# A change to a kernel

A Trainium2 kernel in Tile. Each change is traced through the code before it is run; then its result is given, and at the end why.

## The inputs

From the reference program:

~~~python
kernel_name = 'mk_flamingo_gated_d1_seqx_r4_e6a9f2'
~~~

The reference program's inputs, by name, type and shape:

~~~text
x: float32 [4, 512, 256]
ctx_1024: float32 [4, 1024, 256]
g_xattn: float32 [1]
g_ffn: float32 [1]
L0_xattn_cos: float32 [1024, 32]
L0_xattn_sin: float32 [1024, 32]
L0_xattn_ln_lat_g: float32 [256]
L0_xattn_ln_lat_b: float32 [256]
L0_xattn_ln_ctx_g: float32 [256]
L0_xattn_ln_ctx_b: float32 [256]
L0_xattn_Wq: float32 [256, 1024]
L0_xattn_Wkv: float32 [256, 2048]
L0_xattn_Wo: float32 [1024, 256]
L0_xattn_bo: float32 [256]
L0_ffn_w1: float32 [4, 256, 1024]
L0_ffn_b1: float32 [4, 1024]
L0_ffn_w2: float32 [4, 1024, 256]
L0_ffn_b2: float32 [4, 256]
L0_ffn_wr: float32 [256, 4]
L0_ffn_br: float32 [4]
~~~

## The kernel

This version passes the check below.

~~~python
import math
from contextlib import ExitStack
import concourse.bass as bass
import concourse.tile as tile
from concourse import bass_utils, mybir
from concourse.masks import make_identity
from concourse._compat import with_exitstack
F32 = mybir.dt.float32
F16 = mybir.dt.float16
BF16 = mybir.dt.bfloat16
I32 = mybir.dt.int32
AF = mybir.ActivationFunctionType
ALU = mybir.AluOpType
AX = mybir.AxisListType
WS = 64.0
IWS = 1.0 / WS
PS = 128.0
PMAX = math.exp(11.0) * PS
PMIN = math.exp(-11.0) * PS
EPS = 1e-5
LAG = 2
LO_POOL = ()
@with_exitstack
def kernel_body(
    ctx: ExitStack,
    tc: tile.TileContext,
    x, cx, g_x, g_f, cos, sin, lg, lb, cg, cb, Wq, Wkv, Wo, bo,
    w1, b1, w2, b2, wr, br, out,
):
    nc = tc.nc
    B, N, D = x.shape
    S = cx.shape[1]
    E, _, H = w1.shape
    NT = N // 128
    ST = S // 128
    KT = D // 128
    HT = H // 128
    NTOT = B * NT
    const = ctx.enter_context(tc.tile_pool(name="const", bufs=1))
    big = ctx.enter_context(tc.tile_pool(name="big", bufs=1))
    dram = ctx.enter_context(tc.tile_pool(name="dram", bufs=1, space=bass.MemoryType.DRAM))
    ps_s = ctx.enter_context(tc.tile_pool(name="ps_s", bufs=2, space=bass.MemoryType.PSUM))
    ps_v = ctx.enter_context(tc.tile_pool(name="ps_v", bufs=2, space=bass.MemoryType.PSUM))
    ps_j = ctx.enter_context(tc.tile_pool(name="ps_j", bufs=2, space=bass.MemoryType.PSUM))
    early_cm = tc.tile_pool(name="early", bufs=1)
    early = early_cm.__enter__()
    V = nc.vector
    A = nc.scalar
    G = nc.gpsimd
    PE = nc.tensor
    ident = const.tile([128, 128], F32, name="ident")
    make_identity(nc, ident)
    ident16 = const.tile([128, 128], F16, name="ident16")
    V.tensor_copy(ident16, ident)
    lnps = const.tile([128, 1], F32, name="lnps")
    G.memset(lnps, math.log(PS))
    def mm3(ps, pairs, first=True, last=True):
        n = len(pairs)
        for i, (sh, sl, mh, ml) in enumerate(pairs):
            PE.matmul(ps, sh, mh, start=(first and i == 0), stop=False)
            PE.matmul(ps, sh, ml, start=False, stop=False)
            PE.matmul(ps, sl, mh, start=False, stop=(last and i == n - 1))
    def split_w(dst_hi, dst_lo, src):
        A.activation(dst_hi, src, AF.Copy, scale=WS)
        V.scalar_tensor_tensor(dst_lo, src, WS, dst_hi, ALU.mult, ALU.subtract)
    def col_load(src, n, name):
        t = const.tile([128, n], F32, name=name)
        nc.sync.dma_start(t, src.rearrange("(t p) -> p t", p=128))
        return t
    def ln_load(b):
        ct = []
        for h in range(2):
            t = early.tile([128, 4, D], F32, tag="st", name=f"ctx_{b}_{h}", bufs=2)
            nc.sync.dma_start(t, cx[b, 512 * h:512 * (h + 1)].rearrange("(t p) d -> p t d", p=128))
            ct.append(t)
        xt = big.tile([128, NT, D], F32, tag="x1", name=f"x1_{b}", bufs=2)
        nc.sync.dma_start(xt, x[b].rearrange("(t p) d -> p t d", p=128))
        return ct, xt
    def row_stats(srcs, nm, nx):
        n = len(srcs)
        mv = const.tile([128, ST + NT, 2], F32, tag="mv", name=f"mv_{nm}", bufs=2)
        st = const.tile([128, ST + NT, 6], F32, tag="bst", name=f"bst_{nm}", bufs=2)
        rs = const.tile([128, ST + NT], F32, tag="rs", name=f"rs_{nm}", bufs=2)
        mr = const.tile([128, ST + NT], F32, tag="mr", name=f"mr_{nm}", bufs=2)
        for i, src in enumerate(srcs):
            V.bn_stats(st[:, i, :], src)
            V.bn_aggr(mv[:, i, :], st[:, i, :])
        if n > nx:
            V.tensor_scalar(rs[:, :n - nx], mv[:, :n - nx, 1], EPS, None, ALU.add)
        if nx:
            V.tensor_scalar(rs[:, n - nx:n], mv[:, n - nx:n, 1], 1.0 + EPS, EPS * EPS, ALU.mult, ALU.add)
        A.activation(rs[:, :n], rs[:, :n], AF.Sqrt)
        V.reciprocal(rs[:, :n], rs[:, :n])
        V.scalar_tensor_tensor(mr[:, :n], mv[:, :n, 0], -1.0, rs[:, :n], ALU.mult, ALU.mult)
        return rs, mr
    def norm_row(dst, src, rs, mr, i):
        A.activation(dst, src, AF.Identity, bias=mr[:, i:i + 1], scale=rs[:, i:i + 1])
    def ln_stats(b, ct, xt):
        srcs = [ct[i // 4][:, i % 4, :] for i in range(ST)] + [xt[:, i, :] for i in range(NT)]
        return row_stats(srcs, f"l{b}", NT)
    def ln_transpose(src, gcol, bcol, dst_hi, dst_lo, nm):
        for k in range(KT):
            p = ps_j.tile([128, 512], F32, tag="pj", name=f"lnp_{nm}_{k}")
            for i in range(4):
                PE.transpose(p[:, 128 * i:128 * (i + 1)], src[:, i, 128 * k:128 * (k + 1)], ident)
            t = early.tile([128, 512], F32, tag="T2", name=f"lnt_{nm}_{k}")
            A.activation(t, p, AF.Identity, bias=bcol[:, k:k + 1], scale=gcol[:, k:k + 1])
            A.activation(dst_hi[:, k, :], t, AF.Copy)
            G.tensor_tensor(dst_lo[:, k, :], t, dst_hi[:, k, :], op=ALU.subtract)
    def new_T(b):
        c = early.tile([128, 2, KT, S], F16, tag="ctxT", name=f"ctxT_{b}", bufs=2)
        xt = early.tile([128, 2, KT, N], F16, tag="xT", name=f"xT_{b}")
        return c, xt
    def ln_ctx_T(b, h, ct, rm, cT):
        for i in range(4):
            norm_row(ct[:, i, :], ct[:, i, :], *rm, 4 * h + i)
        ln_transpose(ct, cgc, cbc, cT[:, 0, :, 512 * h:512 * (h + 1)],
                     cT[:, 1, :, 512 * h:512 * (h + 1)], f"c{b}_{h}")
    def ln_x_T(b, xt, rm, xT):
        xn = early.tile([128, 4, D], F32, tag="st", name=f"xn_{b}", bufs=2)
        for i in range(NT):
            norm_row(xn[:, i, :], xt[:, i, :], *rm, ST + i)
        ln_transpose(xn, lgc, lbc, xT[:, 0], xT[:, 1], f"x{b}")
    def add_bo(xt):
        for i in range(NT):
            G.tensor_tensor(xt[:, i, :], xt[:, i, :], bob, op=ALU.add)
    ct0, x0 = ln_load(0)
    cgc = col_load(cg, KT, "cgc")
    cbc = col_load(cb, KT, "cbc")
    lgc = col_load(lg, KT, "lgc")
    lbc = col_load(lb, KT, "lbc")
    rm0 = ln_stats(0, ct0, x0)
    wk_t = early.tile([128, 2, KT, 2, 512], F16, tag="wk", name="wk_t")
    wq_t = early.tile([128, 2, KT, 1024], F16, tag="wq", name="wq_t")
    wv_t = early.tile([128, 2, KT, 1024], F16, tag="wv", name="wv_t")
    wo_t = big.tile([128, 2, 8, D], F16, tag="wo", name="wo_t")
    cT, xT = new_T(0)
    for h in range(2):
        ln_ctx_T(0, h, ct0[h], rm0, cT)
    ln_x_T(0, x0, rm0, xT)
    for k in range(KT):
        s = early.tile([128, 1024], F32, tag="st", name=f"wks{k}", bufs=2)
        nc.sync.dma_start(s, Wkv[128 * k:128 * (k + 1), 0:1024])
        sv = s.rearrange("p (h c d) -> p h c d", c=2, d=32)
        for c in range(2):
            split_w(wk_t[:, 0, k, c, :].rearrange("p (h d) -> p h d", d=32),
                    wk_t[:, 1, k, c, :].rearrange("p (h d) -> p h d", d=32), sv[:, :, c, :])
    CS = early.tile([128, 2, S], F32, tag="CS", name="CS")
    for i, src in enumerate((cos, sin)):
        s = early.tile([128, ST, 4, 32], F32, tag="st", name=f"cs{i}", bufs=2)
        for r in range(4):
            nc.sync.dma_start(s[:, :, r, :], src.rearrange("(t p) d -> p t d", p=128))
        for h in range(2):
            p = ps_j.tile([128, 512], F32, tag="pj", name=f"csp{i}_{h}")
            for t in range(4):
                PE.transpose(p[:, 128 * t:128 * (t + 1)],
                             s[:, 4 * h + t].rearrange("p r d -> p (r d)"), ident)
            A.activation(CS[:, i, 512 * h:512 * (h + 1)], p, AF.Copy, scale=IWS)
    for wt, src, c0 in ((wq_t, Wq, 0), (wv_t, Wkv, 1024)):
        for k in range(KT):
            s = early.tile([128, 1024], F32, tag="st", name=f"wqs{c0}_{k}", bufs=2)
            nc.sync.dma_start(s, src[128 * k:128 * (k + 1), c0:c0 + 1024])
            split_w(wt[:, 0, k, :], wt[:, 1, k, :], s)
    tg = const.tile([128, 4], F32, name="tg")
    nc.sync.dma_start(tg[:, 0:1], g_x.unsqueeze(0).broadcast_to([128, 1]))
    nc.sync.dma_start(tg[:, 1:2], g_f.unsqueeze(0).broadcast_to([128, 1]))
    A.activation(tg[:, 0:2], tg[:, 0:2], AF.Tanh)
    V.tensor_scalar(tg[:, 2:4], tg[:, 0:2], IWS, None, ALU.mult)
    bob = const.tile([128, D], F32, name="bob")
    nc.sync.dma_start(bob, bo.unsqueeze(0).broadcast_to([128, D]))
    V.tensor_scalar(bob, bob, tg[:, 0:1], None, ALU.mult)
    ones16 = const.tile([128, 128], F16, name="ones16")
    G.memset(ones16, 1.0)
    upper16 = const.tile([128, 128], F16, name="upper16")
    G.affine_select(upper16, ones16, pattern=[[1, 128]], compare_op=ALU.is_gt, fill=0.0,
                    base=0, channel_multiplier=-1)
    ones32 = const.tile([128, 128], F32, name="ones32")
    G.memset(ones32, 1.0)
    tokid = const.tile([128, NTOT + 1], I32, name="tokid")
    G.iota(tokid, pattern=[[128, NTOT + 1]], base=0, channel_multiplier=1)
    NTA, NTB = (B - 1) * NT * 2 + E - 1, NT * 2 + E - 1
    tilno = const.tile([128, NTA], F32, name="tilno")
    G.iota(tilno, pattern=[[1, NTA]], base=0, channel_multiplier=0, allow_small_or_imprecise_dtypes=True)
    wr_s = const.tile([128, KT, E], F32, name="wr_s")
    wr_t = const.tile([128, 2, KT, E], F16, name="wr_t")
    nc.sync.dma_start(wr_s, wr.rearrange("(k p) e -> p k e", p=128))
    split_w(wr_t[:, 0], wr_t[:, 1], wr_s)
    brb = const.tile([128, E], F32, name="brb")
    nc.sync.dma_start(brb, br.unsqueeze(0).broadcast_to([128, E]))
    b1c = const.tile([128, E * HT], F32, name="b1c")
    nc.sync.dma_start(b1c, b1.rearrange("e (t p) -> p (e t)", p=128))
    gb1 = const.tile([128, E * HT], F32, name="gb1")
    A.activation(gb1, b1c, AF.Gelu)
    b2s = const.tile([E, D], F32, name="b2s")
    nc.sync.dma_start(b2s, b2)
    def load_wo():
        for k in range(2):
            s = early.tile([128, 4, D], F32, tag="st", name=f"wos_{k}", bufs=2)
            nc.sync.dma_start(s, Wo[512 * k:512 * (k + 1), :].rearrange("(t p) d -> p t d", p=128))
            split_w(wo_t[:, 0, 4 * k:4 * k + 4, :], wo_t[:, 1, 4 * k:4 * k + 4, :], s)
    w1s = [dram.tile([128, 2, KT, H], F16, name=f"w1s_{e}") for e in range(E)]
    w2s = [dram.tile([128, 2, HT, D], F16, name=f"w2s_{e}") for e in range(E)]
    cacc = const.tile([128, D], F32, name="cacc")
    G.memset(cacc, 0.0)
    csum = const.tile([128, D], F32, name="csum")
    def w_chunk(e, which, k):
        def f():
            nm = f"w{which}c_{e}_{k}"
            s = early.tile([128, 1024], F32, tag="st", name=nm, bufs=2)
            hl = early.tile([128, 2, 1024], F16, tag="hl", name=nm + "s", bufs=1)
            if which == 1:
                nc.sync.dma_start(s, w1[e, 128 * k:128 * (k + 1), :])
                split_w(hl[:, 0], hl[:, 1], s)
                nc.sync.dma_start(w1s[e][:, :, k, :], hl)
            else:
                s3 = s.rearrange("p (t d) -> p t d", d=D)
                nc.sync.dma_start(s3, w2[e, 512 * k:512 * (k + 1), :].rearrange("(t p) d -> p t d", p=128))
                split_w(hl[:, 0], hl[:, 1], s)
                nc.sync.dma_start(w2s[e][:, :, 4 * k:4 * k + 4, :].rearrange("p a t d -> p a (t d)"), hl)
                for t in range(4):
                    c = e * HT + 4 * k + t
                    V.scalar_tensor_tensor(cacc, s3[:, t, :], gb1[:, c:c + 1], cacc, ALU.mult, ALU.add)
        return f
    w_chunks = [w_chunk(e, w, k) for e in range(E) for w in (1, 2) for k in range(2)]
    def c_sum():
        pc = ps_j.tile([128, D], F32, tag="pj", name="pc")
        PE.matmul(pc, ones32, cacc, start=True, stop=False)
        PE.matmul(pc, ones32[0:E, :], b2s, start=False, stop=True)
        V.tensor_scalar(csum, pc, tg[:, 1:2], 0.5, ALU.mult, ALU.mult)
    class Unit:
        pass
    def proj_groups(b, g, cT, xT):
        u = Unit()
        u.X = big.tile([128, 4, S], F16, tag="X", name=f"X_{b}_{g}", bufs=2)
        vv = big.tile([128, ST * (260 + 256)], F16, tag="V", name=f"V_{b}_{g}", bufs=2)
        u.V = vv[:, :ST * 260].rearrange("p (s h d) -> p s h d", h=4, d=65)
        u.VL = vv[:, ST * 260:].rearrange("p (s d) -> p s d", d=256)
        u.QD = big.tile([128, 4, N], F16, tag="QD", name=f"QD_{b}_{g}", bufs=2)
        u.QL = big.tile([128, 2, N], F16, tag="QL", name=f"QL_{b}_{g}", bufs=2)
        nm = f"{b}_{g}"
        G.memset(u.V[:, :, :, 64:65], 1.0)
        R = early.tile([128, 4, S], F16, tag="R", name=f"R_{nm}")
        QN = early.tile([128, 2, N], F16, tag="QN", name=f"QN_{nm}")
        T = {}
        groups = []
        def k_group(h, c):
            def f():
                sl = slice(512 * h, 512 * (h + 1))
                p = ps_j.tile([128, 512], F32, tag="pj", name=f"kp_{nm}_{h}_{c}")
                mm3(p, [(wk_t[:, 0, k, c, 128 * g:128 * (g + 1)], wk_t[:, 1, k, c, 128 * g:128 * (g + 1)],
                         cT[:, 0, k, sl], cT[:, 1, k, sl]) for k in range(KT)])
                if c == 0:
                    T[0] = early.tile([128, 512], F32, tag="T1", name=f"T1_{nm}_{h}", bufs=2)
                    T[1] = early.tile([128, 512], F32, tag="T3", name=f"T3_{nm}_{h}", bufs=2)
                    V.tensor_tensor(T[0], p, CS[:, 0, sl], op=ALU.mult)
                    V.tensor_tensor(T[1], p, CS[:, 1, sl], op=ALU.mult)
                else:
                    t2 = early.tile([128, 512], F32, tag="T2", name=f"T2_{nm}_{h}")
                    t4 = early.tile([128, 512], F32, tag="T4", name=f"T4_{nm}_{h}")
                    V.tensor_tensor(t2, p, CS[:, 1, sl], op=ALU.mult)
                    V.tensor_tensor(t4, p, CS[:, 0, sl], op=ALU.mult)
                    G.tensor_tensor(T[0], T[0], t2, op=ALU.subtract)
                    G.tensor_tensor(T[1], T[1], t4, op=ALU.add)
                    for i in range(2):
                        A.activation(R[:, i, sl], T[i], AF.Copy)
                        G.tensor_tensor(R[:, 2 + i, sl], T[i], R[:, i, sl], op=ALU.subtract)
                    if h == 1:
                        for j in range(4):
                            for i in range(4):
                                r0 = 32 * (i if j % 2 == 0 else (i + 2) % 4)
                                nc.sync.dma_start(u.X[r0:r0 + 32, j, :], R[32 * j:32 * j + 32, i, :])
            return f
        def q_group(pr):
            def f():
                c0 = 256 * g + 128 * pr
                p = ps_j.tile([128, 512], F32, tag="pj", name=f"qp_{nm}_{pr}")
                mm3(p, [(wq_t[:, 0, k, c0:c0 + 128], wq_t[:, 1, k, c0:c0 + 128],
                         xT[:, 0, k, :], xT[:, 1, k, :]) for k in range(KT)])
                A.activation(QN[:, pr, :], p, AF.Copy, scale=IWS)
                V.scalar_tensor_tensor(u.QL[:, pr, :], p, IWS, QN[:, pr, :], ALU.mult, ALU.subtract)
                if pr == 1:
                    for o in range(2):
                        for r in range(2):
                            nc.sync.dma_start(
                                u.QD[64 * r:64 * r + 64].rearrange("p (a o) n -> p o a n", o=2)[:, o],
                                QN[64 * o:64 * o + 64])
            return f
        def v_group(sp):
            def f():
                p = ps_j.tile([128, 2, 256], F32, tag="pj", name=f"vp_{nm}_{sp}")
                for i in range(2):
                    st = 2 * sp + i
                    ss = slice(128 * st, 128 * (st + 1))
                    mm3(p[:, i, :], [(cT[:, 0, k, ss], cT[:, 1, k, ss],
                                      wv_t[:, 0, k, 256 * g:256 * (g + 1)], wv_t[:, 1, k, 256 * g:256 * (g + 1)])
                                     for k in range(KT)])
                vh = u.V[:, 2 * sp:2 * sp + 2, :, 0:64]
                p4 = p.rearrange("p a (h d) -> p a h d", d=64)
                A.activation(vh, p4, AF.Copy, scale=IWS)
                V.scalar_tensor_tensor(
                    u.VL[:, 2 * sp:2 * sp + 2, :].rearrange("p a (h d) -> p a h d", d=64),
                    p4, IWS, vh, ALU.mult, ALU.subtract)
            return f
        for h in range(2):
            for c in range(2):
                groups.append(k_group(h, c))
        for pr in range(2):
            groups.append(q_group(pr))
        for sp in range(4):
            groups.append(v_group(sp))
        return u, groups
    def score_slot(u, pr, kt, nm):
        s = ps_s.tile([128, 2, N], F32, tag="S", name=f"s_{nm}")
        ks = slice(128 * kt, 128 * (kt + 1))
        for j in range(2):
            PE.matmul(s[:, j, :], u.X[:, 2 * pr + j, ks], u.QD[:, 2 * pr + j, :], start=True, stop=False)
        for j in range(2):
            PE.matmul(s[:, j, :], u.X[64 * j:64 * j + 64, 2 * pr + j, ks],
                      u.QL[64 * j:64 * j + 64, pr, :], start=False, stop=True)
        e = big.tile([128, 2, N], F32, tag="e", name=f"e_{nm}", bufs=4)
        A.activation(e, s, AF.Exp, bias=lnps, scale=0.125)
        V.tensor_scalar(e, e, PMAX, PMIN, ALU.min, ALU.max)
        eh = e.bitcast(BF16).rearrange("p j (n t) -> p j n t", t=2)[:, :, :, 1]
        lo = big.tile([128, 2, N], F16, tag="lo", name=f"lo_{nm}", bufs=4)
        (G if (8 * pr + kt) in LO_POOL else V).tensor_tensor(lo, e, eh, op=ALU.subtract)
        return eh, lo
    def pv_slot(u, pr, kt, eh, lo, pv):
        for j in range(2):
            h = 2 * pr + j
            vh = u.V[:, kt, h, :]
            vl = u.VL[:, kt, 64 * h:64 * h + 64]
            for n in range(NT):
                nn = slice(128 * n, 128 * (n + 1))
                PE.matmul(pv[j][:, n, :], eh[:, j, nn], vh, start=(kt == 0 and n == 0), stop=False)
                PE.matmul(pv[j][:, n, 0:64], eh[:, j, nn], vl, start=False, stop=False)
                PE.matmul(pv[j][:, n, :], lo[:, j, nn], vh, start=False,
                          stop=(kt == ST - 1 and n == NT - 1))
    def o_finish(b, g, pr, pv, oT):
        nm = f"{b}_{g}_{pr}"
        O = big.tile([128, NT, 2, 64], F32, tag="O", name=f"O_{nm}", bufs=2)
        for j in range(2):
            rc = big.tile([128, NT, 1], F32, tag="rc", name=f"rc_{nm}_{j}", bufs=4)
            V.reciprocal(rc, pv[j][:, :, 64:65])
            V.tensor_tensor(O[:, :, j, :], pv[j][:, :, 0:64], rc.broadcast_to([128, NT, 64]), op=ALU.mult)
        p = ps_j.tile([128, 512], F32, tag="pj", name=f"op_{nm}")
        for n in range(NT):
            PE.transpose(p[:, 128 * n:128 * (n + 1)], O[:, n].rearrange("p j d -> p (j d)"), ident)
        c = 2 * g + pr
        A.activation(oT[0][:, c, :], p, AF.Copy)
        V.tensor_tensor(oT[1][:, c, :], p, oT[0][:, c, :], op=ALU.subtract)
    def wo_groups(b, oT, xt):
        def grp(np_):
            def f():
                p = ps_j.tile([128, 2, 256], F32, tag="pj", name=f"wop_{b}_{np_}")
                for i in range(2):
                    nn = slice(128 * (2 * np_ + i), 128 * (2 * np_ + i + 1))
                    mm3(p[:, i, :], [(oT[0][:, k, nn], oT[1][:, k, nn], wo_t[:, 0, k, :], wo_t[:, 1, k, :])
                                     for k in range(8)])
                xs = xt[:, 2 * np_:2 * np_ + 2, :]
                V.scalar_tensor_tensor(xs, p, tg[:, 2:3], xs, ALU.mult, ALU.add)
            return f
        return [grp(0), grp(1)]
    class Seg:
        def __init__(self, nm, b0, b1, ntl):
            self.nm, self.b0, self.b1, self.ntl = nm, b0, b1, ntl
            self.nt = (b1 - b0) * NT
            self.rows = self.nt * 128
            self.xs = dram.tile([self.rows + 128, 2 * D], F16, name=f"xs_{nm}")
            self.acc = dram.tile([self.rows + 128, D], F32, name=f"acc_{nm}")
            self.tab = dram.tile([ntl * 128, 2], I32, name=f"tab_{nm}")
            self.lgt = const.tile([128, E, self.nt], F32, name=f"lgt_{nm}")
        def init(self):
            z = const.tile([128, D], F32, tag="zero", name=f"z_{self.nm}")
            G.memset(z, 0.0)
            nc.sync.dma_start(self.acc[self.rows:self.rows + 128, :], z)
            nc.sync.dma_start(self.xs[self.rows:self.rows + 128, :], z.bitcast(F16))
            t0 = const.tile([128, self.ntl, 2], I32, name=f"t0_{self.nm}")
            G.memset(t0, 0)
            G.tensor_copy(t0[:, :, 0], tokid[:, self.nt:self.nt + 1].broadcast_to([128, self.ntl]))
            nc.sync.dma_start(self.tab.rearrange("(j p) c -> p j c", p=128), t0)
    segA = Seg("A", 0, B - 1, NTA)
    segB = Seg("B", B - 1, B, NTB)
    def ln2(b, xt):
        seg = segA if b < segA.b1 else segB
        i0 = (b - seg.b0) * NT
        nc.sync.dma_start(seg.acc[i0 * 128:(i0 + NT) * 128, :].rearrange("(t p) d -> p t d", p=128), xt)
        rs, mr = row_stats([xt[:, i, :] for i in range(NT)], f"n{b}", 0)
        xn = big.tile([128, NT, D], F32, tag="e", name=f"xn2_{b}", bufs=4)
        for i in range(NT):
            norm_row(xn[:, i, :], xt[:, i, :], rs, mr, i)
        hl = big.tile([128, NT, 2, D], F16, tag="e", name=f"xhl_{b}", bufs=4)
        A.activation(hl[:, :, 0, :], xn, AF.Copy)
        G.tensor_tensor(hl[:, :, 1, :], xn, hl[:, :, 0, :], op=ALU.subtract)
        nc.sync.dma_start(seg.xs[i0 * 128:(i0 + NT) * 128, :].rearrange("(t p) c -> p t c", p=128),
                          hl.rearrange("p t a d -> p t (a d)"))
        for i in range(NT):
            p = ps_j.tile([128, 2, KT, 128], F16, tag="pj", name=f"x2p_{b}_{i}")
            xt2 = big.tile([128, 2, KT, 128], F16, tag="lo", name=f"xt2_{b}_{i}", bufs=4)
            for a in range(2):
                for k in range(KT):
                    PE.transpose(p[:, a, k, :], hl[:, i, a, 128 * k:128 * (k + 1)], ident16)
            A.activation(xt2, p, AF.Copy)
            pl = ps_j.tile([128, E], F32, tag="pj", name=f"pl_{b}_{i}")
            mm3(pl, [(xt2[:, 0, k, :], xt2[:, 1, k, :], wr_t[:, 0, k, :], wr_t[:, 1, k, :])
                     for k in range(KT)])
            V.scalar_tensor_tensor(seg.lgt[:, :, i0 + i], pl, IWS, brb, ALU.mult, ALU.add)
    def route(seg):
        nm, n, lgt, ntl = seg.nm, seg.nt, seg.lgt, seg.ntl
        def sm(shape, name, dt=F32):
            return const.tile(shape, dt, name=f"{name}_{nm}")
        rank = sm([128, E, n], "rank")
        cmp = sm([128, n], "cmp")
        V.memset(rank, 0.0)
        for i in range(E):
            for j in range(i + 1, E):
                V.tensor_tensor(cmp, lgt[:, i, :], lgt[:, j, :], op=ALU.is_ge)
                V.tensor_tensor(rank[:, j, :], rank[:, j, :], cmp, op=ALU.add)
                V.scalar_tensor_tensor(rank[:, i, :], rank[:, i, :], 1.0, cmp, ALU.add, ALU.subtract)
        sel = sm([128, E, n], "sel")
        V.tensor_scalar(sel, rank, 2.0, None, ALU.is_lt)
        sel16 = sm([128, E, n], "sel16", F16)
        V.tensor_copy(sel16, sel)
        gate = sm([128, E, n], "gate")
        gm = sm([128, n], "gm")
        V.tensor_tensor(gm, lgt[:, 0, :], lgt[:, 1, :], op=ALU.max)
        for e in range(2, E):
            V.tensor_tensor(gm, gm, lgt[:, e, :], op=ALU.max)
        V.tensor_tensor(gate, lgt, gm.unsqueeze(1).broadcast_to([128, E, n]), op=ALU.subtract)
        A.activation(gate, gate, AF.Exp)
        V.tensor_tensor(gate, gate, sel, op=ALU.mult)
        V.tensor_tensor(gm, gate[:, 0, :], gate[:, 1, :], op=ALU.add)
        for e in range(2, E):
            V.tensor_tensor(gm, gm, gate[:, e, :], op=ALU.add)
        V.reciprocal(gm, gm)
        V.tensor_scalar(gm, gm, tg[:, 3:4], None, ALU.mult)
        V.tensor_tensor(gate, gate, gm.unsqueeze(1).broadcast_to([128, E, n]), op=ALU.mult)
        pp = ps_j.tile([128, 2, E, n], F32, tag="pj", name=f"pp_{nm}")
        PE.matmul(pp[:, 0], upper16, sel16, start=True, stop=True)
        PE.matmul(pp[:, 1], ones16, sel16, start=True, stop=True)
        pt = sm([128, 2, E, n], "pt")
        V.tensor_copy(pt, pp)
        off = sm([128, E, n + 1], "off")
        V.memset(off[:, :, 0:1], 0.0)
        for i in range(n):
            V.tensor_tensor(off[:, :, i + 1], off[:, :, i], pt[:, 1, :, i], op=ALU.add)
        thr = sm([128, E, n], "thr")
        V.tensor_scalar(thr, tilno[:, 0:n].unsqueeze(1).broadcast_to([128, E, n]), 128.0, None, ALU.mult)
        V.tensor_tensor(thr, thr, off[:, :, n:n + 1].broadcast_to([128, E, n]), op=ALU.is_lt)
        cum = sm([128, E + 1], "cum")
        V.memset(cum[:, 0:1], 0.0)
        V.tensor_reduce(cum[:, 1:E + 1], thr, op=ALU.add, axis=AX.X)
        for e in range(1, E):
            V.tensor_tensor(cum[:, e + 1:e + 2], cum[:, e + 1:e + 2], cum[:, e:e + 1], op=ALU.add)
        pos = sm([128, E, n], "pos")
        V.tensor_tensor(pos, pt[:, 0], off[:, :, 0:n], op=ALU.add)
        V.scalar_tensor_tensor(pos, cum[:, 0:E].unsqueeze(2).broadcast_to([128, E, n]), 128.0, pos,
                               ALU.mult, ALU.add)
        V.tensor_tensor(pos, pos, sel, op=ALU.mult)
        fst = sm([128, E, n], "fst")
        seen = sm([128, n], "seen")
        V.tensor_copy(fst[:, 0, :], sel[:, 0, :])
        V.tensor_copy(seen, sel[:, 0, :])
        for e in range(1, E):
            V.tensor_tensor(fst[:, e, :], sel[:, e, :], seen, op=ALU.is_gt)
            if e < E - 1:
                V.tensor_tensor(seen, seen, sel[:, e, :], op=ALU.max)
        two = sm([128, 2, 2, n], "two")
        tmp = sm([128, E, n], "tmp")
        for q, src in enumerate((pos, gate)):
            V.tensor_tensor(tmp, src, fst, op=ALU.mult)
            V.tensor_reduce(two[:, q, 0, :], tmp.rearrange("p e n -> p n e"), op=ALU.add, axis=AX.X)
            V.tensor_tensor(tmp, src, tmp, op=ALU.subtract)
            V.tensor_reduce(two[:, q, 1, :], tmp.rearrange("p e n -> p n e"), op=ALU.add, axis=AX.X)
        idx = sm([128, 2, n], "idx", I32)
        V.tensor_copy(idx, two[:, 0])
        dat = sm([128, 2, n, 2], "dat", I32)
        for q in range(2):
            V.tensor_copy(dat[:, q, :, 0], tokid[:, 0:n])
            V.tensor_copy(dat[:, q, :, 1].bitcast(F32), two[:, 1, q, :])
        for i in range(n):
            for q in range(2):
                G.indirect_dma_start(seg.tab, bass.IndirectOffsetOnAxis(ap=idx[:, q, i:i + 1], axis=0),
                                     dat[:, q, i, :], None)
        seg.slot = sm([128, ntl, 2], "slot", I32)
        nc.sync.dma_start(seg.slot, seg.tab.rearrange("(j p) c -> p j c", p=128))
        ej = sm([128, ntl], "ej")
        ec = sm([128, ntl], "ec")
        V.tensor_scalar(ej, tilno[:, 0:ntl], cum[:, 1:2], None, ALU.is_ge)
        for e in range(2, E):
            V.scalar_tensor_tensor(ej, tilno[:, 0:ntl], cum[:, e:e + 1], ej, ALU.is_ge, ALU.add)
        seg.eji = sm([128, ntl], "eji", I32)
        V.tensor_copy(seg.eji, ej)
        seg.hb = sm([128, ntl, HT], "b1x")
        seg.gb = sm([128, ntl, HT], "gbx")
        bt = sm([128, ntl, HT], "btx")
        for dst, src in ((seg.hb, b1c), (seg.gb, gb1)):
            for e in range(E):
                V.tensor_scalar(ec, ej, float(e), None, ALU.is_equal)
                eb = ec.unsqueeze(2).broadcast_to([128, ntl, HT])
                sb = src[:, e * HT:(e + 1) * HT].unsqueeze(1).broadcast_to([128, ntl, HT])
                if e == 0:
                    V.tensor_tensor(dst, eb, sb, op=ALU.mult)
                else:
                    V.tensor_tensor(bt, eb, sb, op=ALU.mult)
                    V.tensor_tensor(dst, dst, bt, op=ALU.add)
        seg.ngb = bt
        V.tensor_scalar(seg.ngb, seg.gb, -1.0, None, ALU.mult)
    def expert_tile(seg, j, late, w1a, w2a):
        nm = f"{seg.nm}{j}"
        xg = late.tile([128, 2, KT, 128], F16, tag="xg", name=f"xg_{nm}", bufs=2)
        G.indirect_dma_start(xg.rearrange("p a k d -> p (a k d)"), None, seg.xs,
                             bass.IndirectOffsetOnAxis(ap=seg.slot[:, j, 0:1], axis=0))
        r = nc.values_load(seg.eji[0:1, j:j + 1], engines=[mybir.EngineType.DVE], min_val=0, max_val=E - 1,
                           skip_runtime_bounds_check_because="a count of E - 1 comparisons")
        w1t = big.tile([128, 2, KT, H], F16, tag="X", name=f"w1t_{nm}", bufs=2)
        w2t = big.tile([128, 2, HT, D], F16, tag="V", name=f"w2t_{nm}", bufs=2)
        V.tensor_copy(w1t.rearrange("p a k h -> p (a k h)"),
                      w1a[:, bass.ds(r, 1), :].rearrange("p e f -> p (e f)"))
        p = ps_j.tile([128, 2, KT, 128], F16, tag="pj", name=f"xgp_{nm}")
        for a in range(2):
            for k in range(KT):
                PE.transpose(p[:, a, k, :], xg[:, a, k, :], ident16)
        xT_ = late.tile([128, 2, KT, 128], F16, tag="xgT", name=f"xgT_{nm}", bufs=2)
        A.activation(xT_, p, AF.Copy)
        hp = ps_s.tile([128, HT, 128], F32, tag="S", name=f"hp_{nm}")
        g_ = late.tile([128, HT, 128], F32, tag="g", name=f"g_{nm}", bufs=2)
        hh = late.tile([128, HT, 128], F16, tag="hh", name=f"hh_{nm}", bufs=2)
        hl = late.tile([128, HT, 128], F16, tag="hl", name=f"hl_{nm}", bufs=2)
        for t in range(HT):
            tt = slice(128 * t, 128 * (t + 1))
            mm3(hp[:, t, :], [(w1t[:, 0, k, tt], w1t[:, 1, k, tt], xT_[:, 0, k, :], xT_[:, 1, k, :])
                              for k in range(KT)])
            A.activation(g_[:, t, :], hp[:, t, :], AF.Gelu, bias=seg.hb[:, j, t:t + 1], scale=IWS)
            A.activation(hh[:, t, :], g_[:, t, :], AF.Identity, bias=seg.ngb[:, j, t:t + 1])
            V.scalar_tensor_tensor(hl[:, t, :], g_[:, t, :], seg.gb[:, j, t:t + 1], hh[:, t, :],
                                   ALU.subtract, ALU.subtract)
        V.tensor_copy(w2t.rearrange("p a t d -> p (a t d)"),
                      w2a[:, bass.ds(r, 1), :].rearrange("p e f -> p (e f)"))
        def fin():
            yp = ps_v.tile([128, D], F32, tag="pv", name=f"yp_{nm}")
            mm3(yp, [(hh[:, t, :], hl[:, t, :], w2t[:, 0, t, :], w2t[:, 1, t, :]) for t in range(HT)])
            y = late.tile([128, D], F32, tag="y", name=f"y_{nm}", bufs=2)
            V.scalar_tensor_tensor(y, yp, seg.slot[:, j, 1:2].bitcast(F32), csum, ALU.mult, ALU.add)
            G.indirect_dma_start(seg.acc, bass.IndirectOffsetOnAxis(ap=seg.slot[:, j, 0:1], axis=0),
                                 y, None, compute_op=ALU.add)
        return fin
    units = [(b, g) for b in range(B) for g in range(4)]
    u_cur, gr = proj_groups(0, 0, cT, xT)
    for f in gr:
        f()
    load_wo()
    add_bo(x0)
    segA.init()
    segB.init()
    pend = []
    oT = None
    wo_prev = []
    xts = {0: x0}
    ln_ = {}
    nT = None
    for ui, (b, g) in enumerate(units):
        if g == 0:
            oT = (big.tile([128, 8, N], F16, tag="oth", name=f"oth_{b}"),
                  big.tile([128, 8, N], F16, tag="otl", name=f"otl_{b}"))
        nxt = units[ui + 1] if ui + 1 < len(units) else None
        extra = []
        if g == 0 and wo_prev:
            extra += wo_prev
            wo_prev = []
        u_next = None
        if nxt is not None:
            if nxt[1] == 0:
                cT, xT = nT
            u_next, gr = proj_groups(nxt[0], nxt[1], cT, xT)
            extra += gr
        if g == 1 and b + 1 < B:
            def l0(b=b):
                ln_["ct"], xts[b + 1] = ln_load(b + 1)
                ln_["rm"] = ln_stats(b + 1, ln_["ct"], xts[b + 1])
            extra.append(l0)
        if g == 2 and b + 1 < B:
            nT = new_T(b + 1)
            def mk(h, b=b, nT=nT):
                return lambda: ln_ctx_T(b + 1, h, ln_["ct"][h], ln_["rm"], nT[0])
            def lx(b=b, nT=nT):
                ln_x_T(b + 1, xts[b + 1], ln_["rm"], nT[1])
                add_bo(xts[b + 1])
            extra += [mk(0), mk(1), lx]
        if g in (0, 3) and ui > 0:
            for _ in range(3):
                if w_chunks:
                    extra.append(w_chunks.pop(0))
        if ui == 13:
            extra.insert(2, lambda: route(segA))
            extra.append(c_sum)
        ei = 0
        for sl in range(16):
            pr, kt = sl // 8, sl % 8
            nm = f"{b}_{g}_{pr}_{kt}"
            eh, lo = score_slot(u_cur, pr, kt, nm)
            while len(pend) >= LAG:
                pend.pop(0)()
            if kt == 0:
                pv = [ps_v.tile([128, NT, 65], F32, tag="pv", name=f"pv_{nm}_{j}") for j in range(2)]
            def do_pv(u=u_cur, pr=pr, kt=kt, eh=eh, lo=lo, pv=pv, b=b, g=g, oT=oT):
                pv_slot(u, pr, kt, eh, lo, pv)
                if kt == ST - 1:
                    o_finish(b, g, pr, pv, oT)
            pend.append(do_pv)
            want = math.ceil(len(extra) * min(1.0, max(0, sl + 1 - LAG) / (14.0 - LAG)))
            while ei < want:
                extra[ei]()
                ei += 1
        if g == 3:
            wo_prev = wo_groups(b, oT, xts[b]) + [lambda b=b: ln2(b, xts[b])]
        u_cur = u_next
    assert not w_chunks
    early_cm.__exit__(None, None, None)
    late = ctx.enter_context(tc.tile_pool(name="late", bufs=1))
    w1a = late.tile([128, E, 2 * KT * H], F16, name="w1a")
    w2a = late.tile([128, E, 2 * HT * D], F16, name="w2a")
    for e in range(E):
        nc.sync.dma_start(w1a[:, e, :], w1s[e].rearrange("p a k h -> p (a k h)"))
        nc.sync.dma_start(w2a[:, e, :], w2s[e].rearrange("p a t d -> p (a t d)"))
    for f in pend:
        f()
    for f in wo_prev:
        f()
    route(segB)
    fin = None
    for seg in (segA, segB):
        for j in range(seg.ntl):
            nf = expert_tile(seg, j, late, w1a, w2a)
            if fin is not None:
                fin()
            fin = nf
            if j == 0 and seg is segB:
                nc.sync.dma_start(out[0:B - 1].rearrange("b n d -> (b n) d"), segA.acc[0:segA.rows, :])
    fin()
    nc.sync.dma_start(out[B - 1], segB.acc[0:segB.rows, :])
_INS = ['x', 'ctx_1024', 'g_xattn', 'g_ffn', 'L0_xattn_cos', 'L0_xattn_sin', 'L0_xattn_ln_lat_g',
        'L0_xattn_ln_lat_b', 'L0_xattn_ln_ctx_g', 'L0_xattn_ln_ctx_b', 'L0_xattn_Wq', 'L0_xattn_Wkv',
        'L0_xattn_Wo', 'L0_xattn_bo', 'L0_ffn_w1', 'L0_ffn_b1', 'L0_ffn_w2', 'L0_ffn_b2', 'L0_ffn_wr',
        'L0_ffn_br']
_OUTS = [((4, 512, 256), 'float32')]
def kernel(**inputs):
    import numpy as _np
    import concourse.bacc as _bacc
    import concourse.tile as _tile
    from concourse import mybir as _mybir
    from concourse.bass_utils import run_bass_kernel_spmd as _run
    nc = _bacc.Bacc("TRN2", target_bir_lowering=False, num_devices=1)
    arrays, args = {}, []
    for name in _INS:
        a = _np.ascontiguousarray(inputs[name])
        arrays[f"in_{name}_dram"] = a
        args.append(nc.dram_tensor(f"in_{name}_dram", a.shape, _mybir.dt.from_np(a.dtype), kind="ExternalInput").ap())
    for i, (shape, dtype) in enumerate(_OUTS):
        dt = _mybir.dt.from_np(_np.dtype(dtype))
        args.append(nc.dram_tensor(f"out_{i}_dram", shape, dt, kind="ExternalOutput").ap())
    with _tile.TileContext(nc, schedule_with_timeline_sim=True) as tc:
        kernel_body(tc, *args)
    r = _run(nc, [arrays], core_ids=[0])
    got = tuple(r.results[0][f"out_{i}_dram"] for i in range(len(_OUTS)))
    return got[0]
~~~

## The check

Each version is built for the chip and then run in the instruction-level simulator with its race detector on. The run must end, and the outputs must be finite and agree with the reference within bounds. A version can fail by a data race, a semaphore race, a deadlock, NaN or inf, wrong values, a read of memory that it has not written, or a refusal by the build. The simulator fills memory that was never written with NaN and refuses most reads of bytes that still belong to an earlier tile. Tile gives a tile its slot at its first write; tiles of one tag take their slots in the order in which the code first writes them, while other ready work may be reordered; a deadlock over slots is found when the kernel is built.

## Change 1, to the kernel above

~~~diff
--- before.py
+++ after.py
@@ -50,8 +50,6 @@
     PE = nc.tensor
     ident = const.tile([128, 128], F32, name="ident")
     make_identity(nc, ident)
-    ident16 = const.tile([128, 128], F16, name="ident16")
-    V.tensor_copy(ident16, ident)
     lnps = const.tile([128, 1], F32, name="lnps")
     G.memset(lnps, math.log(PS))
     def mm3(ps, pairs, first=True, last=True):
@@ -193,6 +191,7 @@
     A.activation(gb1, b1c, AF.Gelu)
     b2s = const.tile([E, D], F32, name="b2s")
     nc.sync.dma_start(b2s, b2)
+    V.tensor_scalar(b2s, b2s, WS, None, ALU.mult)
     def load_wo():
         for k in range(2):
             s = early.tile([128, 4, D], F32, tag="st", name=f"wos_{k}", bufs=2)
@@ -207,26 +206,32 @@
         def f():
             nm = f"w{which}c_{e}_{k}"
             s = early.tile([128, 1024], F32, tag="st", name=nm, bufs=2)
-            hl = early.tile([128, 2, 1024], F16, tag="hl", name=nm + "s", bufs=1)
+            hi = early.tile([128, 1024], F16, tag="T1", name=nm + "h", bufs=2)
+            lo = early.tile([128, 1024], F16, tag="T3", name=nm + "l", bufs=2)
+            s3 = s.rearrange("p (t d) -> p t d", d=D)
             if which == 1:
                 nc.sync.dma_start(s, w1[e, 128 * k:128 * (k + 1), :])
-                split_w(hl[:, 0], hl[:, 1], s)
-                nc.sync.dma_start(w1s[e][:, :, k, :], hl)
+                dh, dl = w1s[e][:, 0, k, :], w1s[e][:, 1, k, :]
             else:
-                s3 = s.rearrange("p (t d) -> p t d", d=D)
                 nc.sync.dma_start(s3, w2[e, 512 * k:512 * (k + 1), :].rearrange("(t p) d -> p t d", p=128))
-                split_w(hl[:, 0], hl[:, 1], s)
-                nc.sync.dma_start(w2s[e][:, :, 4 * k:4 * k + 4, :].rearrange("p a t d -> p a (t d)"), hl)
+                dh, dl = (w2s[e][:, a, 4 * k:4 * k + 4, :].rearrange("p t d -> p (t d)") for a in range(2))
+            A.activation(s, s, AF.Copy, scale=WS)
+            A.activation(hi, s, AF.Copy)
+            G.tensor_tensor(lo, s, hi, op=ALU.subtract)
+            nc.sync.dma_start(dh, hi)
+            nc.sync.dma_start(dl, lo)
+            if which == 2:
+                c = e * HT + 4 * k
+                G.tensor_tensor(s3, s3, gb1[:, c:c + 4].unsqueeze(2).broadcast_to([128, 4, D]), op=ALU.mult)
                 for t in range(4):
-                    c = e * HT + 4 * k + t
-                    V.scalar_tensor_tensor(cacc, s3[:, t, :], gb1[:, c:c + 1], cacc, ALU.mult, ALU.add)
+                    G.tensor_tensor(cacc, cacc, s3[:, t, :], op=ALU.add)
         return f
     w_chunks = [w_chunk(e, w, k) for e in range(E) for w in (1, 2) for k in range(2)]
     def c_sum():
         pc = ps_j.tile([128, D], F32, tag="pj", name="pc")
         PE.matmul(pc, ones32, cacc, start=True, stop=False)
         PE.matmul(pc, ones32[0:E, :], b2s, start=False, stop=True)
-        V.tensor_scalar(csum, pc, tg[:, 1:2], 0.5, ALU.mult, ALU.mult)
+        V.tensor_scalar(csum, pc, tg[:, 3:4], 0.5, ALU.mult, ALU.mult)
     class Unit:
         pass
     def proj_groups(b, g, cT, xT):
@@ -342,12 +347,14 @@
             rc = big.tile([128, NT, 1], F32, tag="rc", name=f"rc_{nm}_{j}", bufs=4)
             V.reciprocal(rc, pv[j][:, :, 64:65])
             V.tensor_tensor(O[:, :, j, :], pv[j][:, :, 0:64], rc.broadcast_to([128, NT, 64]), op=ALU.mult)
-        p = ps_j.tile([128, 512], F32, tag="pj", name=f"op_{nm}")
-        for n in range(NT):
-            PE.transpose(p[:, 128 * n:128 * (n + 1)], O[:, n].rearrange("p j d -> p (j d)"), ident)
+        Oh = big.tile([128, 2, NT, 128], F16, tag="Oh", name=f"Oh_{nm}", bufs=2)
+        Of = O.rearrange("p n j d -> p n (j d)")
+        A.activation(Oh[:, 0], Of, AF.Copy)
+        G.tensor_tensor(Oh[:, 1], Of, Oh[:, 0], op=ALU.subtract)
         c = 2 * g + pr
-        A.activation(oT[0][:, c, :], p, AF.Copy)
-        V.tensor_tensor(oT[1][:, c, :], p, oT[0][:, c, :], op=ALU.subtract)
+        for a in range(2):
+            nc.sync.dma_start_transpose(oT[a][:, c, :].rearrange("p (n q) -> p n q", q=128),
+                                        Oh[:, a].rearrange("p n d -> p (n d)"))
     def wo_groups(b, oT, xt):
         def grp(np_):
             def f():
@@ -394,12 +401,9 @@
         nc.sync.dma_start(seg.xs[i0 * 128:(i0 + NT) * 128, :].rearrange("(t p) c -> p t c", p=128),
                           hl.rearrange("p t a d -> p t (a d)"))
         for i in range(NT):
-            p = ps_j.tile([128, 2, KT, 128], F16, tag="pj", name=f"x2p_{b}_{i}")
             xt2 = big.tile([128, 2, KT, 128], F16, tag="lo", name=f"xt2_{b}_{i}", bufs=4)
-            for a in range(2):
-                for k in range(KT):
-                    PE.transpose(p[:, a, k, :], hl[:, i, a, 128 * k:128 * (k + 1)], ident16)
-            A.activation(xt2, p, AF.Copy)
+            nc.sync.dma_start_transpose(xt2.rearrange("p a k q -> p (a k) q"),
+                                        hl[:, i].rearrange("p a d -> p (a d)"))
             pl = ps_j.tile([128, E], F32, tag="pj", name=f"pl_{b}_{i}")
             mm3(pl, [(xt2[:, 0, k, :], xt2[:, 1, k, :], wr_t[:, 0, k, :], wr_t[:, 1, k, :])
                      for k in range(KT)])
@@ -507,7 +511,7 @@
         V.tensor_scalar(seg.ngb, seg.gb, -1.0, None, ALU.mult)
     def expert_tile(seg, j, late, w1a, w2a):
         nm = f"{seg.nm}{j}"
-        xg = late.tile([128, 2, KT, 128], F16, tag="xg", name=f"xg_{nm}", bufs=2)
+        xg = big.tile([128, 2, KT, 128], F16, tag="Oh", name=f"xg_{nm}", bufs=2)
         G.indirect_dma_start(xg.rearrange("p a k d -> p (a k d)"), None, seg.xs,
                              bass.IndirectOffsetOnAxis(ap=seg.slot[:, j, 0:1], axis=0))
         r = nc.values_load(seg.eji[0:1, j:j + 1], engines=[mybir.EngineType.DVE], min_val=0, max_val=E - 1,
@@ -516,14 +520,10 @@
         w2t = big.tile([128, 2, HT, D], F16, tag="V", name=f"w2t_{nm}", bufs=2)
         V.tensor_copy(w1t.rearrange("p a k h -> p (a k h)"),
                       w1a[:, bass.ds(r, 1), :].rearrange("p e f -> p (e f)"))
-        p = ps_j.tile([128, 2, KT, 128], F16, tag="pj", name=f"xgp_{nm}")
-        for a in range(2):
-            for k in range(KT):
-                PE.transpose(p[:, a, k, :], xg[:, a, k, :], ident16)
-        xT_ = late.tile([128, 2, KT, 128], F16, tag="xgT", name=f"xgT_{nm}", bufs=2)
-        A.activation(xT_, p, AF.Copy)
+        xT_ = big.tile([128, 2, KT, 128], F16, tag="lo", name=f"xgT_{nm}", bufs=4)
+        nc.sync.dma_start_transpose(xT_.rearrange("p a k q -> p (a k) q"), xg.rearrange("p a k d -> p (a k d)"))
         hp = ps_s.tile([128, HT, 128], F32, tag="S", name=f"hp_{nm}")
-        g_ = late.tile([128, HT, 128], F32, tag="g", name=f"g_{nm}", bufs=2)
+        g_ = big.tile([128, HT, 128], F32, tag="e", name=f"g_{nm}", bufs=4)
         hh = late.tile([128, HT, 128], F16, tag="hh", name=f"hh_{nm}", bufs=2)
         hl = late.tile([128, HT, 128], F16, tag="hl", name=f"hl_{nm}", bufs=2)
         for t in range(HT):
@@ -539,7 +539,7 @@
         def fin():
             yp = ps_v.tile([128, D], F32, tag="pv", name=f"yp_{nm}")
             mm3(yp, [(hh[:, t, :], hl[:, t, :], w2t[:, 0, t, :], w2t[:, 1, t, :]) for t in range(HT)])
-            y = late.tile([128, D], F32, tag="y", name=f"y_{nm}", bufs=2)
+            y = big.tile([128, D], F32, tag="O", name=f"y_{nm}", bufs=2)
             V.scalar_tensor_tensor(y, yp, seg.slot[:, j, 1:2].bitcast(F32), csum, ALU.mult, ALU.add)
             G.indirect_dma_start(seg.acc, bass.IndirectOffsetOnAxis(ap=seg.slot[:, j, 0:1], axis=0),
                                  y, None, compute_op=ALU.add)
@@ -586,10 +586,9 @@
                 ln_x_T(b + 1, xts[b + 1], ln_["rm"], nT[1])
                 add_bo(xts[b + 1])
             extra += [mk(0), mk(1), lx]
-        if g in (0, 3) and ui > 0:
-            for _ in range(3):
-                if w_chunks:
-                    extra.append(w_chunks.pop(0))
+        for _ in range(2 if g == 3 else 1):
+            if w_chunks:
+                extra.append(w_chunks.pop(0))
         if ui == 13:
             extra.insert(2, lambda: route(segA))
             extra.append(c_sum)
~~~

### Trace

1. The diff, hunk by hunk.
- `ident16` and its copy are removed (const, 256 B per partition).
- `b2s` is multiplied in place by WS on VectorE.
- `w_chunk`: tag "hl" (early, 1 buffer) goes. `hi` takes tag "T1" and `lo` takes tag "T3" (early, 2 buffers each). `s` keeps tag "st" (2 buffers). The split moves to ScalarE and GpSimd, and the `cacc` sum moves to GpSimd.
- `c_sum` uses `tg[:, 3:4]`.
- `o_finish`: PE transposes are replaced by `Oh` (big, 2 buffers) and two `dma_start_transpose` calls into `oT`.
- `ln2` and `expert_tile`: transposes by DMA. `xg` moves to tag "Oh", `xT_` to "lo", `g_` to "e", `y` to "O".
- Main loop: chunks are popped in every unit, two at g == 3 and one otherwise, appended after the other extras.

2. `ident16`: its old readers were the transposes in `ln2` and `expert_tile`, and both are removed. No printed line still names it.

3. Scales. `s` becomes 64·w, `hi` is its fp16 rounding and `lo` is the rest, as in `split_w`. `cacc` is now 64 times larger, `b2s` is 64 times larger, and `tg[:, 3:4]` is tanh(g_f)·IWS, because `tg[:, 2:4]` is `tg[:, 0:2]` times IWS. The product equals the old `csum`. This closes.

4. In-place writes in the chunk. `G.tensor_tensor(s3, s3, gb1...)` follows `lo = s - hi`, and `hi` and `lo` are separate tiles. The DMA stores read `hi` and `lo`, not `s`. The four adds into `cacc` form one chain whose dependencies Tile tracks. All operands are in SBUF, so the rule against GpSimd on PSUM is not touched.

5. Sizes. `hi` is 1024·2 = 2048 B, and T[0] is 512·4 = 2048 B, so the T1 slots do not grow. "Oh" adds 2·(2·4·128·2) = 4096 B to big. The removed "hl" gave back 2·1024·2 = 4096 B, and `ident16` another 256 B. `g_` is 4096 B, equal to an "e" slot. `xT_` is 1024 B, under the 2048 B of "lo". `y` is 1024 B, under the 2048 B of "O". The late pool shrinks. Space closes.

6. DMA transposes. `Oh[:, a]` is [128, 512] fp16, and the destination is [128, 4, 128] fp16 in SBUF. The Trainium skill (DMA) asks for HWDGE, a 2-byte dtype, an SBUF destination and partitions in multiples of 16; all hold. All three sites issue from `nc.sync`, so there is one transposing stream. Block n of the output holds (j d) on the partitions and tokens along the free dim, as the PE transposes gave. `Oh` is on GpSimd and ScalarE from SBUF `O`, which is legal.

7. Chunk count. `w_chunks` has E·4 entries. The passing code offers 7 units · 3 = 21 pops and asserts emptiness, so E is at most 5. The new loop offers 5 per batch entry, 20 in all. With E = 4 the 16 chunks end at ui = 12 (15 after ui = 11), before `c_sum` at ui = 13. E is 4, by the printed shape of `L0_ffn_w1`; this closes.

8. Slot order in "st". Question: can a chunk now land while both "st" slots hold live data? For ui = 1 (b = 0, g = 1) the extras are ten projection groups for unit (0,2), then `l0`, then one chunk, since `for _ in range(2 if g == 3 else 1)` runs after `extra.append(l0)`. `l0` calls `ln_load(1)`, which allocates `ctx_1_0` and `ctx_1_1`, both `tag="st"`, `bufs=2`. Their later readers are `ln_ctx_T(b + 1, h, ln_["ct"][h], ...)`, appended only at g == 2. After `l0` both slots are therefore taken until `ln_ctx_T(1, 0, ...)` has finished its transposes. The chunk's `s` is the third "st" tile, and its first write is `nc.sync.dma_start(s, ...)`. It needs the slot of `ctx_1_0`.

9. That alone is not a cycle if `ln_ctx_T(1, 0)` can run first, since ready work may be reordered. The question is what `ln_ctx_T` needs that stands behind the chunk. For ui = 2 the extras are the ten groups of unit (0,3), then mk(0), mk(1), lx, chunk. `k_group(0, 0)` takes a "pj" tile `p`, fills it by matmul, then allocates T[0] with tag "T1" and T[1] with tag "T3". The first writes of these tags follow code order, so T[0] comes after the chunk's `hi`, whose first write is `A.activation(hi, s, AF.Copy)`. That needs `s` to be loaded.

10. Following the PSUM side: "pj" has 2 buffers. `p` of `k_group(0, 0)` cannot be released before `V.tensor_tensor(T[0], p, CS...)`, which waits for T1. `p` of `k_group(0, 1)` can be read into `t2` and `t4` and freed, but `t2` (tag "T2", one buffer) stays live for `G.tensor_tensor(T[0], T[0], t2)`. `p` of `k_group(1, 0)` then takes the second "pj" slot and is stuck on T1 as well. No "pj" slot is left for `lnp_c1_0_0` in `ln_transpose`, which comes later in code order. Its `t` also needs "T2", still held by `t2`.

11. The ring: chunk `s` waits for the release of `ctx_1_0`; that waits for `ln_ctx_T(1, 0)`; that waits for "pj" and "T2"; those wait for T[0]; T[0] stands behind the chunk's `hi` in T1; `hi` waits for `s`. Could another "st" slot be free? No: `ctx_1_1` holds the other and is read only by mk(1), later still. Could reordering break the ring? Each link is a slot, a same-tag order or a data dependency, and none is a mere priority. The old condition `g in (0, 3)` kept chunks out of the span between `l0` and the layer-norm transposes, and used no T1 slot.

12. Remaining places. At g == 2 the chunk comes after `lx`, where the `ctx` and `xn` tiles have had all their readers in code order. At g == 0 and g == 3 no `ctx` tile is live. T[0] and T[1] are shared by `k_group` c = 0 and c = 1, and no chunk falls between them. In `expert_tile`, `y` in "O" and `xg` in "Oh" start after the last `o_finish`.

13. Weighing: arithmetic, space, operands and transposes close. The chunk at ui = 1 after `l0` closes a ring of slots on every schedule, found during scheduling before any simulation. The forecast is a deadlock over "st", T1 and "pj".

Verdict before the run: it deadlocks (chance of passing: 4 in 100).

### Result

The version deadlocked.

~~~text
DeadlockException: Deadlock detected!
Tile x1_2_5091 (needed by I-5092, InstDMACopy from kernel.py::75) is waiting for a slot of tag 'x1' of pool 'big' (bufs=2); all of that tag's slots are held by x1_0_86, x1_1_1824.
Tile w1c_0_1_1893 (needed by I-1896, InstDMACopy from kernel.py::213) is waiting for a slot of tag 'st' of pool 'early' (bufs=2); all of that tag's slots are held by ctx_1_0_1820, ctx_1_1_1822.
Tile kp_0_3_1_1_2202 (needed by I-2203, InstMatmult from kernel.py::58) is waiting for a slot of tag 'pj' of pool 'ps_j' (bufs=2); all of that tag's slots are held by kp_0_3_0_0_2095, kp_0_3_1_0_2157.
Tile V_1_1_3549 (needed by I-3552, InstMemset from kernel.py::246) is waiting for a slot of tag 'V' of pool 'big' (bufs=2); all of that tag's slots are held by V_0_3_1971, V_1_0_2791.
If the tiles on a line above must be live at the same time, raise bufs= for their tag or give some of them another tag.
  line 660, in kernel: with _tile.TileContext(nc, schedule_with_timeline_sim=True) as tc:
~~~

## Trying a fix

Step 11 found this ring: w1c_0_1_1893 waits in 'st' behind ctx_1_0_1820 and ctx_1_1_1822, while kp_0_3_0_0_2095 and kp_0_3_1_0_2157 fill 'pj'. The chunk must precede l0 whenever l0 exists; g == 2 can keep its chunk after lx.

~~~diff
--- before.py
+++ after.py
@@ -589,5 +589,5 @@
         for _ in range(2 if g == 3 else 1):
             if w_chunks:
-                extra.append(w_chunks.pop(0))
+                extra.insert(len(extra) - int(g == 1 and b + 1 < B), w_chunks.pop(0))
         if ui == 13:
             extra.insert(2, lambda: route(segA))
~~~

At g == 1 the chunk now allocates and finishes with 'st', T1 and T3 before l0 takes both 'st' slots, for every b with a successor. At g == 2 it still follows lx. The pop count stays 20, and 16 chunks with E = 4 end before c_sum. No space is added. The remaining risk is a second fault hidden behind the build failure, chiefly in the new DMA transposes or slot sharing in expert_tile; both appear consistent. Chance of passing: 86 in 100.

The patched version passed the check.

The run confirms the moved chunk, in the simulator and not on a chip. The patch cures the fault for the check and keeps every pop; it gives up having `l0` load both "st" slots ahead of the chunk. The chunk does not have to be finished with T1 and T3 before `l0` takes both "st" slots, as the try says: the stores of `hi` and `lo` may still be running then. It is enough that its "st" slot comes ahead of the `ctx` tiles. "The chunk must precede l0" is too strong: a chunk queued after `lx` would also fall outside the span. No other place shows this slip. The other hunks ran only together, so none is proven alone.

## Why change 1 failed

The deciding rule comes from the code and Tile's slot order: between the first write of tiles that fill a tag and their last readers, no job may be queued that needs that tag and also stands ahead of those readers, through another tag or through data that they wait for. Before the change, the condition `g in (0, 3) and ui > 0` kept chunks out of that span. The T1/T3 sharing remains in the patched version, protected only by placement.

On a chip. The build stops while the instructions are being ordered, so no program exists and nothing reaches a chip.

The trace in hindsight. Steps 8 to 11 decided it, and they hold but for one phrase: step 11 says that `ctx_1_1` is read only by mk(1), yet `ln_stats` in `l0` reads it too. The slot is still held until mk(1), so the ring stands. Recounted: ten groups per unit, 21 pops offered in the passing kernel, 20 in the failing and the patched one, 4096 B for "Oh". The fault does not depend on E, and the `assert not w_chunks` passed with 20 pops, which bounds E at 5. The deadlock settles the doubt in step 11 whether reordering could break the ring. The scales of step 3 and the transposes of step 6 were never run in the failing version; the patched version, whose only difference is the line that queues a chunk, passed with them.

To carry over. When a queued job is moved to new loop positions and its temporaries share tags with other work, list for each new position which tiles hold its slots and whether their last readers come later in code order. Then follow the shared tags and the data to see whether those readers wait on the job.
